# A change to a kernel

A Trainium2 kernel in raw Bass. Each change is traced through the code before it is run; then its result is given, and at the end why.

## The inputs

The reference program's inputs, by name, type and shape:

~~~text
x: float32 [8, 128, 256]
ctx_2048: float32 [8, 128, 256]
mask_BxS2_bk0: bool [8, 128]
mask_BxS2_ik0: int32 [8, 128]
g_xattn: float32 [2]
g_ffn: float32 [2]
L0_ffn_w1: float32 [1024, 256]
L0_ffn_w2: float32 [1024, 256]
L0_ffn_w3: float32 [256, 1024]
L1_xattn_Wq: float32 [256, 256]
L1_xattn_bq: float32 [256]
L1_xattn_Wk: float32 [256, 256]
L1_xattn_bk: float32 [256]
L1_xattn_Wv: float32 [256, 256]
L1_xattn_bv: float32 [256]
L1_xattn_Wo: float32 [256, 256]
L1_xattn_bo: float32 [256]
L1_xattn_ln_gamma: float32 [256]
L1_xattn_ln_beta: float32 [256]
L1_xattn_residual_scale: float32 []
L1_ffn_w_gate: float32 [1024, 256]
L1_ffn_w_up: float32 [1024, 256]
L1_ffn_w_down: float32 [256, 1024]
~~~

## The kernel

This version passes the check below. Parts that the changes do not touch are left out, as marked.

~~~python
import math
from contextlib import ExitStack
import concourse.bass as bass
from concourse import mybir
P = 128
NT = 8
D = 256
DC = D // P
FF = 1024
FC = FF // P
HALF = FF // 2
GS = 64
NH = 16
HD = D // NH
HB32 = 32
CT4 = P // HB32
HPC = P // HD
TG = 512
NG = NT * P // TG
TPG = TG // P
QB = 127.0
Q_EPS = 1e-5
LN_EPS = 1e-5
NEG = 1e30
MAGIC = 1.5 * 2.0 ** 23
CLIP = 50.0
EXP_HI = math.exp(CLIP)
EXP_LO = math.exp(-CLIP)
RES_MAX = 0.3
F32 = mybir.dt.float32
F32R = mybir.dt.float32r
U8 = mybir.dt.uint8
I32 = mybir.dt.int32
ALU = mybir.AluOpType
ACT = mybir.ActivationFunctionType
AX = mybir.AxisListType
def live(u):
    return 0 <= u < NT
def need(eng, sem, value):
    if value > 0:
        eng.wait_ge(sem, value)
def pipeline(step, lag=1):
    for t in range(NT + lag):
        step(t, t % 2)
def gated_block(nc, x, ctx, ctx_t, mask_b, mask_i, scalars, w0_in, w3_0, wqkvo, bq, bk, bv, bo,
                gamma, beta, w1_in, wd_1, ident_in, heads_in, out):
    with ExitStack() as stack:
        def sb(name, shape, dt=F32):
            return stack.enter_context(nc.sbuf_tensor(name, shape, dt))
        def sem(name):
            return stack.enter_context(nc.semaphore(name))
        X = sb("X", [P, NT, D])
        CTX = sb("CTX", [P, NT, D])
        CTXT = sb("CTXT", [P, DC, NT * P])
        MASK8 = sb("MASK8", [P, NT, P], U8)
        MASKS = sb("MASKS", [P, 2, NT, P])
        MASKF = MASKS[:, 0, :, :]
        MASKB = MASKS[:, 1, :, :]
        MASKI = sb("MASKI", [P, NT], I32)
        SC_HI = sb("SC_HI", [P, NT])
        GATES = sb("GATES", [P, 5])
        TANHG = sb("TANHG", [P, 4])
        VG = sb("VG", [P, NT])
        ident = sb("ident", [P, P])
        HM = sb("HM", [P, HPC])
        ONES = sb("ONES", [P, P])
        WARM = sb("WARM", [P, 1])
        MHALF = sb("MHALF", [P, 1])
        WRAW = sb("WRAW", [P, 3, DC * FF])
        SGN = sb("SGN", [P, 3, DC * FF], F32R)
        ABSP = sb("ABSP", [P, 3 * NT])
        ABSS = sb("ABSS", [P, 3])
        WSC = sb("WSC", [P, 3])
        WHI = sb("WHI", [P, 3, DC * FF], F32R)
        WLO = sb("WLO", [P, 3, DC * FF], F32R)
        WQK = sb("WQK", [P, 4, DC, D])
        BQ = sb("BQ", [P, DC])
        BK = sb("BK", [P, DC])
        BV = sb("BV", [P, D])
        BO = sb("BO", [P, D])
        GAM = sb("GAM", [P, D])
        BET = sb("BET", [P, D])
        RES = sb("RES", [P, 1])
        ST = sb("ST", [P, 2, 6])
        STA = sb("STA", [P, NT, 6])
        MVS = sb("MVS", [P, NT, 2])
        RSTD = sb("RSTD", [P, NT])
# ... lines 88 to 93 left out
        XH = sb("XH", [P, 2, D])
        HT = sb("HT", [P, 2, DC, P])
        SM = sb("SM", [P, 2, P])
        NMX = sb("NMX", [P, 2])
        EX = sb("EX", [P, 2, P])
        SUM = sb("SUM", [P, 2])
        RC = sb("RC", [P, 1])
        RR = sb("RR", [P, 1])
        ET = sb("ET", [P, 2, P])
        XSD = sb("XSD", [P, 2, 4])
        XR = sb("XR", [P, 4])
        XV = sb("XV", [P, D])
        XQ = sb("XQ", [P, 2, D])
        XQH = sb("XQH", [P, 2, DC, P], F32R)
        XQL = sb("XQL", [P, 2, DC, P], F32R)
        SIL = sb("SIL", [P, 2, HALF])
        HBQ = sb("HBQ", [P, 4, FF])
        HB = HBQ[:, 0:2, :]
        HSD = sb("HSD", [P, 2, FF // GS])
        HR = sb("HR", [P, 2, FF // GS])
        HQ = HBQ[:, 2:4, :]
        HQH = sb("HQH", [P, FC, P], F32R)
        HQL = sb("HQL", [P, FC, P], F32R)
        V1 = sb("V1", [P, 2, NH, HB32])
        SEL = sb("SEL", [P, 2 * CT4, HB32])
        SPREAD = sb("SPREAD", [P, 2 * DC, P])
        KTA = MASKS[:].rearrange("p a t n -> p (a t n)").rearrange("p (t c n) -> p t c n", t=NT,
                                                                    c=DC)
        VA = CTX
        PAR = sb("PAR", [P, 2])
        BQM = sb("BQM", [P, DC, 2])
        QM = sb("QM", [P, 2, DC, 2, P])
        PR = HBQ[:].rearrange("p (b a) n -> p b (a n)", b=2)
        RD = sb("RD", [P, P // 2])
        OT = sb("OT", [P, D])
        DL = sb("DL", [P, D])
        XD = sb("XD", [P, D])
        PV = sb("PV", [P, D])
        D1 = sb("D1", [P, D])
        D2 = sb("D2", [P, D])
        HTH = SGN[:, 0, :].rearrange("p (c n) -> p c n", c=DC)
        HTL = SGN[:, 1, :].rearrange("p (c n) -> p c n", c=DC)
        GUH = SGN[:, 2, 0:2 * TG].rearrange("p (b n) -> p b n", b=2)
        GUL = SGN[:, 2, 2 * TG:4 * TG].rearrange("p (b n) -> p b n", b=2)
        SG = WRAW[:, 2, 0:2 * TG].rearrange("p (b n) -> p b n", b=2)
        GU = WRAW[:, 2, 2 * TG:4 * TG].rearrange("p (b n) -> p b n", b=2)
        PB = [stack.enter_context(nc.psum_tensor(f"PB{i}", [P, 512], F32)) for i in range(8)]
        def sgn(m, c, a, b):
            return SGN[:, m, c * FF + a:c * FF + b]
        def sgn3(j):
            return SGN[:, 2, j * D:(j + 1) * D]
        def wcol(W, m, c, j):
            return W[:, m, c * FF + j * P:c * FF + (j + 1) * P]
        def wdown(W, j):
            return W[:, 2, j * D:(j + 1) * D]
        def down_bank(g, k):
            return PB[((4, 7), (5, 6))[g % 2][k // 2]][:, (k % 2) * D:(k % 2 + 1) * D]
        def flat(W):
            return W[:].rearrange("p m n -> p (m n)")
        def head_at(h):
            c, j, e = h // HPC, h % HPC // 2, h % 2
            return j * 4 * P + (2 * c + e) * P
        ld = {n: sem("ld_" + n) for n in ("x", "x2", "ctxt", "ctx", "mask", "small", "ident", "w0",
                                          "w3", "qk", "bias", "w1", "wd")}
        set_act, set_dve, set_pool = sem("set_act"), sem("set_dve"), sem("set_pool")
        set_a = sem("set_a")
# ... lines 160 to 165 left out
        x_done = sem("x_done")
        ln_done = sem("ln_done")
        xt_done = sem("xt_done")
        a_ht, a_sc, a_mk, a_mb, a_mx = (sem("a_" + n) for n in ("ht", "sc", "mk", "mb", "mx"))
        a_ex, a_te, a_et, a_ro, a_rc = (sem("a_" + n) for n in ("ex", "te", "et", "ro", "rc"))
        w_sgn, w_abs, w_abs1 = sem("w_sgn"), sem("w_abs"), sem("w_abs1")
        w_hi, w_lo = sem("w_hi"), sem("w_lo")
        wsum, wsc = sem("wsum"), sem("wsc")
        (b_xd, b_xq, b_xh, b_xl, b_gu, b_sil, b_h, b_am, b_sd, b_r, b_v, b_w, b_hq, b_ht, b_hh,
         b_hl, b_y) = (sem("b_" + n) for n in ("xd", "xq", "xh", "xl", "gu", "sil", "h", "am",
                                               "sd", "r", "v", "w", "hq", "ht", "hh", "hl", "y"))
# ... lines 177 to 188 left out
        def _(sp):
            for part, ts in (("x", slice(0, NT // 2)), ("x2", slice(NT // 2, NT))):
                sp.dma_start(X[:, ts, :], x.rearrange("t p d -> p t d")[:, ts, :]
                             ).then_inc(ld[part], 16)
            sp.dma_start(CTXT[:], ctx_t.rearrange("c p n -> p c n")).then_inc(ld["ctxt"], 16)
            sp.dma_start(CTX[:], ctx.rearrange("t p d -> p t d")).then_inc(ld["ctx"], 16)
            sp.dma_start(WRAW[:, 0:2, :].rearrange("p m (c n) -> p m c n", c=DC),
                         w0_in.rearrange("m c p n -> p m c n")).then_inc(ld["w0"], 16)
            sp.dma_start(WRAW[:, 2, :].rearrange("p (j n) -> p j n", j=FC),
                         w3_0.rearrange("j p n -> p j n")).then_inc(ld["w3"], 16)
            sp.dma_start(MASKI[:], mask_i).then_inc(ld["bias"], 16)
            for dst, src in ((BV[:], bv), (BO[:], bo), (GAM[:], gamma), (BET[:], beta)):
                sp.dma_start(dst, src.partition_broadcast(P)).then_inc(ld["bias"], 16)
            for dst, src in ((BQ[:], bq), (BK[:], bk), (HM[:], heads_in)):
                sp.dma_start(dst, src).then_inc(ld["bias"], 16)
            sp.dma_start(WQK[:], wqkvo.rearrange("m c p n -> p m c n")).then_inc(ld["qk"], 16)
            sp.wait_ge(w_sgn, NT)
            sp.wait_ge(w_abs, NT)
            sp.wait_ge(w_abs1, NT)
            sp.dma_start(WRAW[:, 0:2, :].rearrange("p m (c n) -> p m c n", c=DC),
                         w1_in.rearrange("m c p n -> p m c n")).then_inc(ld["w1"], 16)
            sp.dma_start(WRAW[:, 2, :].rearrange("p (j n) -> p j n", j=FC),
                         wd_1.rearrange("j p n -> p j n")).then_inc(ld["wd"], 16)
            o = out.rearrange("(i b) p d -> i p b d", b=2)
            for i in range(NT // 2):
                sp.wait_ge(x_done, 2 * i + 3 * NT + 2)
                sp.dma_start(o[i], X[:, 2 * i:2 * i + 2, :]).then_inc(stored, 16)
            sp.wait_ge(stored, 16 * NT // 2)
        @block.gpsimd
        def _(pool):
            nc.gpsimd.memset(MHALF[:], -0.5).then_inc(set_pool, 1)
            nc.gpsimd.memset(ONES[:], 1.0).then_inc(set_pool, 1)
            nc.gpsimd.memset(V1[:], 0.0).then_inc(set_pool, 1)
            nc.gpsimd.memset(SEL[:], 0.0).then_inc(set_pool, 1)
            pool.wait_ge(set_pool, 4)
            for r in range(2 * CT4):
                nc.gpsimd.memset(SEL[:, r, r:r + 1], 1.0).then_inc(set_pool, 1)
            nc.gpsimd.memset(SEL[:, 0, 2 * CT4:], 1.0).then_inc(set_pool, 1)
            def rstd(t, m):
                pool.wait_ge(ve_ready, m + 3)
                nc.gpsimd.tensor_tensor(RSTD[:, bass.ds(t, 1)], MVS[:, bass.ds(t, 1), 1],
                                        MHALF[:], ALU.pow).then_inc(rstd_ready, 1)
# ... lines 231 to 247 left out
            def halves(buf, p, half):
                return buf[:, p, half * HALF:(half + 1) * HALF].rearrange("p (g s) -> p g s",
                                                                          s=GS)
            def spread(buf, p, half):
                g = HALF // GS
                return buf[:, p, half * g:(half + 1) * g].unsqueeze(2).broadcast_to([P, g, GS])
            def scale_h(t, p, half):
                pool.wait_ge(b_r, 2 * t + half + 1)
                h = halves(HB, p, half)
                nc.gpsimd.tensor_tensor(h, h, spread(HR, p, half), ALU.mult).then_inc(b_v, 1)
            def quantised_h(t, p, half):
                need(pool, b_ht, 2 * t - 3 + half)
                pool.wait_ge(b_w, 4 * t + 2 * half + 2)
                nc.gpsimd.tensor_tensor(halves(HQ, p, half), halves(HB, p, half),
                                        spread(HSD, p, half), ALU.mult).then_inc(b_hq, 1)
            def w_lo_slice(t):
                pool.wait_ge(w_hi, t + 1)
                s = bass.ds(t * D, D)
                nc.gpsimd.tensor_tensor(WLO[:, :, s], WRAW[:, :, s],
                                        WHI[:, :, s].bitcast(F32), ALU.subtract
                                        ).then_inc(w_lo, 1)
            def step_b(t, p):
                if live(t - 1):
                    quantised_h(t - 1, 1 - p, 1)
                if live(t):
                    scale_h(t, p, 0)
                if live(t - 1):
                    w_lo_slice(t - 1)
                if live(t):
                    scale_h(t, p, 1)
                    quantised_h(t, p, 0)
                if live(t - 2):
                    rstd(t - 2, t - 2 + NT)
# ... lines 281 to 324 left out
        def _(dve):
            def stats_sum(t, p, m):
                dve.wait_ge(x_done, m + 1)
                nc.vector.bn_stats(ST[:, p, :], X[:, t, :]).then_inc(st_done, 1)
            def stats_mean(t, p, m):
                dve.wait_ge(st_done, m + 1)
                nc.vector.bn_aggr(MVS[:, t, :], ST[:, p, :]).then_inc(mv_ready, 1)
            def stats_eps(t, m):
                dve.wait_ge(mv_ready, m + 1)
                nc.vector.tensor_scalar(MVS[:, t, 1:2], MVS[:, t, 1:2], LN_EPS, None, ALU.add
                                        ).then_inc(ve_ready, 1)
            def stats(t, p, m):
                stats_sum(t, p, m)
                stats_mean(t, p, m)
                stats_eps(t, m)
            def norm(t, p, stage):
                n = t + stage * NT
                need(dve, xt_done, n - 1)
                if stage == 0:
                    dve.wait_ge(rstd_ready, 1 if t < NT // 2 else 2)
                else:
                    dve.wait_ge(rstd_ready, n - NT + 3)
                nc.vector.tensor_scalar(XH[:, p, :], X[:, t, :], MVS[:, bass.ds(t, 1), 0],
                                        RSTD[:, bass.ds(t, 1)], ALU.subtract, ALU.mult
                                        ).then_inc(ln_done, 1)
            for half in range(2):
                ts = range(half * NT // 2, (half + 1) * NT // 2)
                dve.wait_ge(ld[("x", "x2")[half]], 16)
                for t in ts:
                    nc.vector.bn_stats(STA[:, t, :], X[:, t, :]).then_inc(st_in, 1)
# ... lines 355 to 358 left out
                th = slice(ts[0], ts[-1] + 1)
                nc.vector.tensor_scalar(MVS[:, th, 1], MVS[:, th, 1], LN_EPS, None, ALU.add
                                        ).then_inc(ve_ready, 1)
            norm(0, 0, 0)
            norm(1, 1, 0)
            dve.wait_ge(ld["mask"], 16)
            nc.vector.tensor_copy(MASKF, MASK8[:]).then_inc(set_dve, 1)
            dve.wait_ge(set_dve, 1)
            nc.vector.tensor_scalar(MASKB, MASKF, -1.0, NEG, ALU.add, ALU.mult
                                    ).then_inc(set_dve, 1)
            nc.vector.tensor_reduce(VG[:], MASKF, AX.X, ALU.max).then_inc(set_dve, 1)
            dve.wait_ge(set_dve, 3)
            dve.wait_ge(set_act, 1)
            nc.vector.tensor_scalar(VG[:], VG[:], TANHG[:, 0:1], None, ALU.mult
                                    ).then_inc(set_a, 1)
            def step_a(t, p):
                if live(t):
                    dve.wait_ge(a_sc, t + 1)
                    need(dve, a_ex, t - 1)
                    nc.vector.scalar_tensor_tensor(
                        out=SM[:, p, :], in0=PB[2 + p][:, 0:P], scalar=1.0 / math.sqrt(D),
                        in1=MASKF[:, t, :], op0=ALU.mult, op1=ALU.mult).then_inc(a_mk, 1)
                if live(t - 1):
                    dve.wait_ge(a_ex, t)
                    nc.vector.reciprocal(RC[:], SUM[:, 1 - p:2 - p]).then_inc(a_rc, 1)
                if live(t):
                    dve.wait_ge(a_mk, t + 1)
                    nc.vector.tensor_tensor(SM[:, p, :], SM[:, p, :], MASKB[:, t, :], ALU.add
                                            ).then_inc(a_mb, 1)
                if live(t - 1):
                    dve.wait_ge(a_rc, 2 * t - 1)
                    nc.vector.tensor_tensor(RR[:], RC[:], VG[:, bass.ds(t - 1, 1)], ALU.mult
                                            ).then_inc(a_rc, 1)
                if live(t):
                    dve.wait_ge(a_mb, t + 1)
                    nc.vector.tensor_reduce(NMX[:, p:p + 1], SM[:, p, :], AX.X, ALU.max,
                                            negate=True).then_inc(a_mx, 1)
                if live(t + 2):
                    norm(t + 2, p, 0)
                if live(t - 1):
                    dve.wait_ge(a_rc, 2 * t)
                    dve.wait_ge(a_ro, t)
                    nc.vector.scalar_tensor_tensor(
                        out=X[:, t - 1, :], in0=PB[7 - p][:, 0:D], scalar=RR[:],
                        in1=X[:, t - 1, :], op0=ALU.mult, op1=ALU.add).then_inc(x_done, 1)
                if live(t - 2):
                    stats_mean(t - 2, p, t - 2)
                if live(t - 1):
                    stats_sum(t - 1, 1 - p, t - 1)
                if live(t - 2):
                    stats_eps(t - 2, t - 2)
                if t == 1:
                    dve.wait_ge(ld["w0"], 16)
                if live(t - 2):
                    nc.vector.tensor_reduce(ABSP[:, bass.ds(t - 2, 1)],
                                            WRAW[:, 0, bass.ds((t - 2) * D, D)], AX.X, ALU.add,
                                            apply_absolute_value=True).then_inc(w_abs1, 1)
            dve.wait_ge(set_a, 1)
            pipeline(step_a, lag=0)
            x_groups = [P, D // GS, GS]
            def x_view(buf):
                return buf.rearrange("p (g s) -> p g s", s=GS)
            def x_absmax(t, p):
                dve.wait_ge(ln_done, t + NT + 1)
                nc.vector.tensor_reduce(XSD[:, p, :], x_view(XH[:, p, :]), AX.X, ALU.max,
                                        apply_absolute_value=True).then_inc(b_xd, 1)
            def x_step(t, p):
                dve.wait_ge(b_xd, 5 * t + 1)
                nc.vector.tensor_scalar(XSD[:, p, :], XSD[:, p, :], Q_EPS, 1.0 / QB, ALU.max,
                                        ALU.mult).then_inc(b_xd, 1)
            def x_recip(t, p):
                dve.wait_ge(b_xd, 5 * t + 2)
                nc.vector.reciprocal(XR[:], XSD[:, p, :]).then_inc(b_xd, 1)
            def x_scale(t, p):
                dve.wait_ge(b_xd, 5 * t + 3)
                nc.vector.tensor_tensor(x_view(XV[:]), x_view(XH[:, p, :]),
                                        XR[:].unsqueeze(2).broadcast_to(x_groups), ALU.mult
                                        ).then_inc(b_xd, 1)
            def x_round(t, p):
                dve.wait_ge(b_xd, 5 * t + 4)
                nc.vector.tensor_scalar(XV[:], XV[:], MAGIC, -MAGIC, ALU.add, ALU.add
                                        ).then_inc(b_xd, 1)
            def x_quantised(t, p):
                dve.wait_ge(b_xd, 5 * t + 5)
                nc.vector.tensor_tensor(x_view(XQ[:, p, :]), x_view(XV[:]),
                                        XSD[:, p, :].unsqueeze(2).broadcast_to(x_groups),
                                        ALU.mult).then_inc(b_xq, 1)
            def quant_x(t, p):
                norm(t, p, 1)
                x_absmax(t, p)
                x_step(t, p)
                x_recip(t, p)
                x_scale(t, p)
                x_round(t, p)
                x_quantised(t, p)
# ... lines 454 to 463 left out
            def h_part(p, half):
                return HB[:, p, half * HALF:(half + 1) * HALF]
            def h_groups(half):
                return slice(half * HALF // GS, (half + 1) * HALF // GS)
# ... lines 468 to 480 left out
            def h_step(t, p, half):
                dve.wait_ge(b_am, 2 * t + half + 1)
                nc.vector.tensor_scalar(HSD[:, p, h_groups(half)], HSD[:, p, h_groups(half)],
                                        Q_EPS, 1.0 / QB, ALU.max, ALU.mult).then_inc(b_sd, 1)
            def h_recip(t, p, half):
                dve.wait_ge(b_sd, 2 * t + half + 1)
                nc.vector.reciprocal(HR[:, p, h_groups(half)], HSD[:, p, h_groups(half)]
                                     ).then_inc(b_r, 1)
            def update_b(u, p):
                dve.wait_ge(b_y, 2 * u + 2)
                nc.vector.scalar_tensor_tensor(
                    out=X[:, u, :], in0=PB[7][:, 0:D], scalar=WSC[:, 2:3], in1=X[:, u, :],
                    op0=ALU.mult, op1=ALU.add).then_inc(x_done, 1)
            def lo_h(u, k):
                dve.wait_ge(b_hh, 2 * u + k + 1)
                js = slice(4 * k, 4 * k + 4)
                nc.vector.tensor_tensor(HQL[:, js, :].rearrange("p c n -> p (c n)"), PB[5 + k][:],
                                        HQH[:, js, :].rearrange("p c n -> p (c n)").bitcast(F32),
                                        ALU.subtract).then_inc(b_hl, 1)
            def step_b(t, p):
                u, pu = t + 1, 1 - p
                quant = live(u) and not (t == 0)
                if quant:
                    norm(u, pu, 1)
                    x_absmax(u, pu)
                    x_step(u, pu)
                h_product(t, p, 0)
                if quant:
                    x_recip(u, pu)
                h_absmax(t, p, 0)
                if quant:
                    x_scale(u, pu)
                h_step(t, p, 0)
                if quant:
                    x_round(u, pu)
                h_recip(t, p, 0)
                if quant:
                    x_quantised(u, pu)
                if live(t - 1):
                    lo_h(t - 1, 0)
                if t == 0:
                    lo_x(1, 1)
                h_product(t, p, 1)
                if live(t - 2):
                    update_b(t - 2, p)
                h_absmax(t, p, 1)
                if live(t - 2):
                    stats_sum(t - 2, p, t - 2 + NT)
                h_step(t, p, 1)
                if live(t - 2):
                    stats_mean(t - 2, p, t - 2 + NT)
                h_recip(t, p, 1)
                if quant:
                    lo_x(u, pu)
                if live(t - 2):
                    stats_eps(t - 2, t - 2 + NT)
                if live(t - 1):
                    lo_h(t - 1, 1)
            dve.wait_ge(w_abs1, NT)
            dve.wait_ge(w_abs, NT)
            nc.vector.tensor_reduce(ABSS[:], ABSP[:].rearrange("p (m n) -> p m n", m=3), AX.X,
                                    ALU.add).then_inc(wsum, 1)
            dve.wait_ge(ld["bias"], 16 * 8)
            n0 = 3
            nc.vector.tensor_reduce(PAR[:], HM[:].rearrange("p (j e) -> p e j", e=2), AX.X,
                                    ALU.add).then_inc(set_q, 1)
            dve.wait_ge(set_q, 1)
            nc.vector.tensor_tensor(BQM[:], BQ[:].unsqueeze(2).broadcast_to([P, DC, 2]),
                                    PAR[:].unsqueeze(1).broadcast_to([P, DC, 2]), ALU.mult
                                    ).then_inc(set_q, 1)
            nc.vector.tensor_scalar(SC_HI[:], MASKI[:], 0.5, None, ALU.is_gt).then_inc(set_dve, 1)
            nc.vector.tensor_scalar(RES[:], GATES[:, 4:5], 0.0, RES_MAX, ALU.max, ALU.min
                                    ).then_inc(set_dve, 1)
            dve.wait_ge(set_dve, n0 + 2)
            nc.vector.tensor_scalar(SC_HI[:], SC_HI[:], EXP_HI, EXP_LO, ALU.mult, ALU.max
                                    ).then_inc(set_dve, 1)
            nc.vector.tensor_scalar(BO[:], BO[:], RES[:], None, ALU.mult).then_inc(set_dve, 1)
            nc.vector.tensor_scalar(GAM[:], GAM[:], TANHG[:, 1:2], None, ALU.mult
                                    ).then_inc(set_dve, 1)
            nc.vector.tensor_scalar(BET[:], BET[:], TANHG[:, 1:2], None, ALU.mult
                                    ).then_inc(set_c, 1)
            dve.wait_ge(set_dve, n0 + 5)
            quant_x(1, 1)
            dve.wait_ge(wsum, 2)
            nc.vector.tensor_scalar(WSC[:], PB[5][:, 0:3], 1.0 / (D * FF), None, ALU.mult
                                    ).then_inc(wsc, 1)
            dve.wait_ge(wsc, 1)
            nc.vector.tensor_scalar(WSC[:, 2:3], WSC[:, 2:3], TANHG[:, 2:3], None, ALU.mult
                                    ).then_inc(wsc, 1)
            dve.wait_ge(wsc, 2)
            pipeline(step_b, lag=0)
            norm(0, 0, 2)
            norm(1, 1, 2)
# ... lines 574 to 579 left out
            def gu_d(n):
                b = n % 2
                dve.wait_ge(d_sil, n + 1)
                nc.vector.tensor_tensor(GU[:, b, :], SG[:, b, :], PB[2 * b + 1][:], ALU.mult
                                        ).then_inc(d_g, 1)
# ... lines 585 to 651 left out
            def update_d(g):
                for k in range(TPG):
                    t = TPG * g + k
                    if k == 0:
                        dve.wait_ge(d_sum, g + 1)
                    if k == 2:
                        dve.wait_ge(d_dn, FC * (g + 1))
                    nc.vector.scalar_tensor_tensor(
                        out=X[:, t, :], in0=down_bank(g, k), scalar=TANHG[:, 3:4],
                        in1=X[:, t, :], op0=ALU.mult, op1=ALU.add).then_inc(x_done, 1)
            for n in range(2, NG * FC):
                gu_d(n)
# ... lines 664 to 672 left out
            update_d(NG - 1)
        @block.scalar
        def _(act):
            act.dma_start(ident[:], ident_in).then_inc(ld["ident"], 16)
            act.dma_start(MASK8[:], mask_b.partition_broadcast(P)).then_inc(ld["mask"], 16)
            act.dma_start(GATES[:], scalars.partition_broadcast(P)).then_inc(ld["small"], 16)
            act.wait_ge(ld["small"], 16)
            nc.scalar.activation(TANHG[:], GATES[:, 0:4], ACT.Tanh).then_inc(set_act, 1)
            def warm(func):
                nc.scalar.activation(WARM[:], TANHG[:, 0:1], func).then_inc(set_act, 1)
                warm.count += 1
                act.wait_ge(set_act, warm.count)
            warm.count = 1
            def copy_ht(t, p, bank, ready, used, done, base=0):
                act.wait_ge(ready, t + base + 1)
                need(act, used, t - 1)
                nc.scalar.copy(HT[:, p, :, :].rearrange("p c n -> p (c n)"), PB[bank][:, 0:D]
                               ).then_inc(done, 1)
            def sign_slice(t):
                s = bass.ds(t * 3 * D, 3 * D)
                nc.scalar.activation(flat(SGN)[:, s], flat(WRAW)[:, s], ACT.Sign
                                     ).then_inc(w_sgn, 1)
            def abs_slice(t):
                for k in range(2):
                    chunk = 2 * t + k
                    s = bass.ds((NT + chunk) * D, D)
                    mm = nc.scalar.activation(flat(WHI)[:, s], flat(WRAW)[:, s], ACT.Abs,
                                              accum_out=ABSP[:, bass.ds(NT + chunk, 1)])
                mm.then_inc(w_abs, 1)
            def step_a(t, p):
                if live(t):
                    act.wait_ge(a_mx, t + 1)
                    need(act, a_te, t - 1)
                    need(act, a_rc, 2 * t - 2)
                    nc.scalar.activation(EX[:, p, :], SM[:, p, :], ACT.Exp,
                                         bias=NMX[:, p:p + 1], accum_out=SUM[:, p:p + 1]
                                         ).then_inc(a_ex, 1)
                    act.wait_ge(a_te, t + 1)
                    need(act, a_ro, t - 1)
                    nc.scalar.copy(ET[:, p, :], PB[4 + p][:, 0:P]).then_inc(a_et, 1)
                if live(t + 2):
                    copy_ht(t + 2, p, p, xt_done, a_sc, a_ht)
                if t == 1:
                    act.wait_ge(ld["w0"], 16)
                if t == 2:
                    act.wait_ge(ld["w3"], 16)
                if live(t - 1):
                    sign_slice(t - 1)
                    abs_slice(t - 1)
            copy_ht(0, 0, 0, xt_done, a_sc, a_ht)
            copy_ht(1, 1, 1, xt_done, a_sc, a_ht)
            pipeline(step_a, lag=0)
            sign_slice(NT - 1)
            def hi_x(t, p):
                act.wait_ge(xt_done, t + NT + 1)
                need(act, b_gu, 2 * (t - 1))
                nc.scalar.copy(XQH[:, p, :, :].rearrange("p c n -> p (c n)"), PB[4][:, 0:D]
                               ).then_inc(b_xh, 1)
            def kv_out(t):
                act.wait_ge(c_kv, t + 1)
                for c in range(DC):
                    nc.scalar.activation(KTA[:, bass.ds(t, 1), c, :],
                                         PB[5][:, c * P:(c + 1) * P].unsqueeze(1),
                                         ACT.Identity, bias=BK[:, c:c + 1]).then_inc(c_kt, 1)
                nc.scalar.copy(VA[:, bass.ds(t, 1), :], PB[5][:, D:2 * D].unsqueeze(1)
                               ).then_inc(c_va, 1)
            def hi_slice(t):
                if t == 0:
                    act.wait_ge(ld["w1"], 16)
                    act.wait_ge(ld["wd"], 16)
                s = bass.ds(t * D, D)
                nc.scalar.copy(WHI[:, :, s], WRAW[:, :, s]).then_inc(w_hi, 1)
# ... lines 745 to 754 left out
            def silu(t, half):
                act.wait_ge(b_gu, 2 * t + half + 1)
                need(act, b_h, 2 * t + half - 1)
                nc.scalar.activation(SIL[:, half, :], PB[2 * half][:], ACT.Silu,
                                     scale=WSC[:, 0:1]).then_inc(b_sil, 1)
            def round_h(t, p, half):
                h = HB[:, p, half * HALF:(half + 1) * HALF]
                act.wait_ge(b_v, 2 * t + half + 1)
                nc.scalar.activation(h, h, ACT.Copy, bias=MAGIC).then_inc(b_w, 1)
                act.wait_ge(b_w, 4 * t + 2 * half + 1)
                nc.scalar.activation(h, h, ACT.Copy, bias=-MAGIC).then_inc(b_w, 1)
            def hi_h(u, k):
                act.wait_ge(b_ht, 2 * u + k + 1)
                need(act, b_y, 2 * u + k - 1)
                nc.scalar.copy(HQH[:, 4 * k:4 * k + 4, :].rearrange("p c n -> p (c n)"),
                               PB[5 + k][:]).then_inc(b_hh, 1)
            def step_b(t, p):
                if live(t):
                    silu(t, 0)
                if live(t - 1):
                    round_h(t - 1, 1 - p, 1)
                    hi_h(t - 1, 0)
                if live(t):
                    if t == 0:
                        hi_x(1, 1)
                    silu(t, 1)
                if live(t + 1) and not (t == 0):
                    hi_x(t + 1, 1 - p)
                if live(t):
                    round_h(t, p, 0)
                if live(t - 1):
                    hi_h(t - 1, 1)
                if live(t):
                    kv_out(t)
                    hi_slice(t)
            hi_x(0, 0)
            abs_slice(NT - 1)
            warm(ACT.Silu)
            act.wait_ge(ld["bias"], 16 * 8)
            act.wait_ge(a_mb, NT)
            act.wait_ge(wsc, 2)
            pipeline(step_b, lag=0)
            copy_ht(0, 0, 4, xt_done, c_q, c_ht, 2 * NT)
            round_h(NT - 1, 1, 1)
# ... lines 799 to 801 left out
            def hi_d(u):
                act.wait_ge(d_t, u + 1)
                nc.scalar.copy(HTH[:, :, bass.ds(u * P, P)],
                               PB[6][:, D:2 * D].rearrange("p (c n) -> p c n", c=DC)
                               ).then_inc(d_hh, 1)
            def exp_c(t, p, b):
                act.wait_ge(c_s, 4 * t + b + 1)
                need(act, c_pv, t - 1)
                nc.scalar.activation(PR[:, p, b * 512:(b + 1) * 512], PB[b][:], ACT.Exp,
                                     scale=1.0 / math.sqrt(HD)).then_inc(c_ex, 1)
            def values_out(u):
                act.wait_ge(c_pv, u + 1)
                need(act, c_o, u)
                nc.scalar.copy(PV[:], PB[6][:, 0:D]).then_inc(c_pc, 1)
            def centred(u):
                act.wait_ge(c_of, u + 1)
                need(act, c_d2, u)
                nc.scalar.activation(D1[:], DL[:], ACT.Identity, bias=OFF2[:], scale=RSTD2[:]
                                     ).then_inc(c_d1, 1)
# ... lines 821 to 842 left out
            def silu_d(n):
                b = n % 2
                act.wait_ge(d_gu, n + 1)
                nc.scalar.activation(SG[:, b, :], PB[2 * b][:], ACT.Silu).then_inc(d_sil, 1)
            def hi_gu(n):
                act.wait_ge(d_g, n + 1)
                nc.scalar.copy(GUH[:, n % 2, :], GU[:, n % 2, :]).then_inc(d_gh, 1)
# ... lines 850 to 861 left out
                    centred(NT - 1)
        @block.tensor
        def _(pe):
            pe.wait_ge(ld["ident"], 16)
            pe.wait_ge(set_pool, 2 * CT4 + 5)
            def transpose_x(src, bank, done):
                for c in range(DC):
                    mm = nc.tensor.transpose(PB[bank][:, c * P:(c + 1) * P],
                                             src[:, c * P:(c + 1) * P], ident[:])
                mm.then_inc(done, 1)
            def xt_a(t, p):
                pe.wait_ge(ln_done, t + 1)
                need(pe, a_ht, t - 1)
                transpose_x(XH[:, p, :], p, xt_done)
            def scores_a(t, p):
                pe.wait_ge(a_ht, t + 1)
                need(pe, a_mk, t - 1)
                for c in range(DC):
# ... lines 880 to 883 left out
            def step_a(t, p):
                if live(t + 1):
                    scores_a(t + 1, 1 - p)
                if live(t):
                    pe.wait_ge(a_ex, t + 1)
                    need(pe, a_et, t - 1)
                    nc.tensor.transpose(PB[4 + p][:, 0:P], EX[:, p, :], ident[:]
                                        ).then_inc(a_te, 1)
                if live(t + 2):
                    xt_a(t + 2, p)
                if live(t):
                    pe.wait_ge(a_et, t + 1)
                    need(pe, x_done, t - 1)
                    nc.tensor.matmul(PB[6 + p][:, 0:D], ET[:, p, :], CTX[:, t, :],
                                     start=True, stop=True).then_inc(a_ro, 1)
# ... lines 899 to 904 left out
            def transpose_xq(t, p):
                pe.wait_ge(b_xq, t + 1)
                need(pe, b_xl, t)
                transpose_x(XQ[:, p, :], 4, xt_done)
            def gate_up(t, p, half):
                need(pe, b_h, 2 * t + half - 1)
                a, b = half * HALF, (half + 1) * HALF
                for m in range(2):
                    for c in range(DC):
                        for k, part in enumerate((XQH, XQL)):
                            mm = nc.tensor.matmul(
                                PB[2 * half + m][:], part[:, p, c, :], sgn(m, c, a, b),
                                start=(c == 0 and k == 0), stop=(c == DC - 1 and k == 1))
                mm.then_inc(b_gu, 1)
            def down_b(u, k):
                if k == 0:
                    need(pe, x_done, u + NT)
                pe.wait_ge(b_hl, 2 * u + k + 1)
                for j in range(4 * k, 4 * k + 4):
                    for i, part in enumerate((HQH, HQL)):
                        mm = nc.tensor.matmul(PB[7][:, 0:D], part[:, j, :], sgn3(j),
                                              start=(j == 0 and i == 0),
                                              stop=(j == FC - 1 and i == 1))
                mm.then_inc(b_y, 1)
# ... lines 929 to 951 left out
            def step_b(t, p):
                if live(t):
                    pe.wait_ge(b_xl, t + 1)
                    gate_up(t, p, 0)
                if t == 0:
                    pe.wait_ge(wsum, 1)
                    nc.tensor.matmul(PB[5][:, 0:3], ONES[:], ABSS[:], start=True, stop=True
                                     ).then_inc(wsum, 1)
                    pe.wait_ge(wsc, 1)
                if live(t - 1):
                    transpose_hq(t - 1, 1 - p, 0)
                if live(t - 2):
                    down_b(t - 2, 1)
                if t == 0:
                    transpose_xq(1, 1)
                if live(t):
                    gate_up(t, p, 1)
                if live(t + 1) and not (t == 0):
                    transpose_xq(t + 1, 1 - p)
                if live(t - 1):
                    transpose_hq(t - 1, 1 - p, 1)
                if live(t):
                    kv(t, p)
                if live(t - 1):
                    down_b(t - 1, 0)
# ... lines 977 to 982 left out
            def xt_c(t, p):
                pe.wait_ge(ln_done, t + 1 + 2 * NT)
                need(pe, c_qm, 4 * t)
                transpose_x(XH[:, p, :], 4, xt_done)
# ... lines 987 to 1133 left out
def kernel(**inputs):
# ... lines 1135 to 1139 left out
    args = [nc.dram_tensor(n, a.shape, mybir.dt.from_np(a.dtype), kind="ExternalInput").ap()
            for n, a in arrays.items()]
    out = nc.dram_tensor("out_dram", (NT, P, D), F32, kind="ExternalOutput").ap()
# ... lines 1143 to 1147 left out
    def up(w):
        return w.T.reshape(DC, P, w.shape[0])
    def down(w):
        return w.T.reshape(FC, P, D)
# ... lines 1152 to 1175 left out
~~~

## The check

Each version is built for the chip and then run in the instruction-level simulator with its race detector on. The run must end, and the outputs must be finite and agree with the reference within bounds. A version can fail by a data race, a semaphore race, a deadlock, NaN or inf, wrong values, a read of memory that it has not written, or a refusal by the build. The simulator fills memory that was never written with NaN and refuses most reads of bytes that still belong to an earlier tile.

## Change 1, to the kernel above

~~~diff
--- before.py
+++ after.py
@@ -27,6 +27,7 @@
 EXP_HI = math.exp(CLIP)
 EXP_LO = math.exp(-CLIP)
 RES_MAX = 0.3
+WARMUPS = 14
 F32 = mybir.dt.float32
 F32R = mybir.dt.float32r
 U8 = mybir.dt.uint8
@@ -68,7 +69,7 @@
         MHALF = sb("MHALF", [P, 1])
         WRAW = sb("WRAW", [P, 3, DC * FF])
         SGN = sb("SGN", [P, 3, DC * FF], F32R)
-        ABSP = sb("ABSP", [P, 3 * NT])
+        ABSP = sb("ABSP", [P, NT + 6])
         ABSS = sb("ABSS", [P, 3])
         WSC = sb("WSC", [P, 3])
         WHI = sb("WHI", [P, 3, DC * FF], F32R)
@@ -153,7 +154,7 @@
         def head_at(h):
             c, j, e = h // HPC, h % HPC // 2, h % 2
             return j * 4 * P + (2 * c + e) * P
-        ld = {n: sem("ld_" + n) for n in ("x", "x2", "ctxt", "ctx", "mask", "small", "ident", "w0",
+        ld = {n: sem("ld_" + n) for n in ("x", "x2", "ctxt", "ctx", "mask", "small", "ident", "w0", "w0b",
                                           "w3", "qk", "bias", "w1", "wd")}
         set_act, set_dve, set_pool = sem("set_act"), sem("set_dve"), sem("set_pool")
         set_a = sem("set_a")
@@ -166,11 +167,11 @@
         x_done = sem("x_done")
         ln_done = sem("ln_done")
         xt_done = sem("xt_done")
-        a_ht, a_sc, a_mk, a_mb, a_mx = (sem("a_" + n) for n in ("ht", "sc", "mk", "mb", "mx"))
+        a_ht, a_sc, a_mk, a_mx = (sem("a_" + n) for n in ("ht", "sc", "mk", "mx"))
         a_ex, a_te, a_et, a_ro, a_rc = (sem("a_" + n) for n in ("ex", "te", "et", "ro", "rc"))
         w_sgn, w_abs, w_abs1 = sem("w_sgn"), sem("w_abs"), sem("w_abs1")
         w_hi, w_lo = sem("w_hi"), sem("w_lo")
-        wsum, wsc = sem("wsum"), sem("wsc")
+        wsum, wsc, wsum3, wsc3 = sem("wsum"), sem("wsc"), sem("wsum3"), sem("wsc3")
         (b_xd, b_xq, b_xh, b_xl, b_gu, b_sil, b_h, b_am, b_sd, b_r, b_v, b_w, b_hq, b_ht, b_hh,
          b_hl, b_y) = (sem("b_" + n) for n in ("xd", "xq", "xh", "xl", "gu", "sil", "h", "am",
                                                "sd", "r", "v", "w", "hq", "ht", "hh", "hl", "y"))
@@ -192,8 +193,10 @@
                              ).then_inc(ld[part], 16)
             sp.dma_start(CTXT[:], ctx_t.rearrange("c p n -> p c n")).then_inc(ld["ctxt"], 16)
             sp.dma_start(CTX[:], ctx.rearrange("t p d -> p t d")).then_inc(ld["ctx"], 16)
-            sp.dma_start(WRAW[:, 0:2, :].rearrange("p m (c n) -> p m c n", c=DC),
-                         w0_in.rearrange("m c p n -> p m c n")).then_inc(ld["w0"], 16)
+            for m in range(2):
+                sp.dma_start(WRAW[:, m, :].rearrange("p (c n) -> p c n", c=DC),
+                             w0_in.rearrange("m c p n -> p m c n")[:, m, :, :]
+                             ).then_inc(ld[("w0", "w0b")[m]], 16)
             sp.dma_start(WRAW[:, 2, :].rearrange("p (j n) -> p j n", j=FC),
                          w3_0.rearrange("j p n -> p j n")).then_inc(ld["w3"], 16)
             sp.dma_start(MASKI[:], mask_i).then_inc(ld["bias"], 16)
@@ -203,10 +206,12 @@
                 sp.dma_start(dst, src).then_inc(ld["bias"], 16)
             sp.dma_start(WQK[:], wqkvo.rearrange("m c p n -> p m c n")).then_inc(ld["qk"], 16)
             sp.wait_ge(w_sgn, NT)
-            sp.wait_ge(w_abs, NT)
+            sp.wait_ge(w_abs, 4)
             sp.wait_ge(w_abs1, NT)
             sp.dma_start(WRAW[:, 0:2, :].rearrange("p m (c n) -> p m c n", c=DC),
                          w1_in.rearrange("m c p n -> p m c n")).then_inc(ld["w1"], 16)
+            sp.wait_ge(w_sgn, NT + 2)
+            sp.wait_ge(w_abs, 6)
             sp.dma_start(WRAW[:, 2, :].rearrange("p (j n) -> p j n", j=FC),
                          wd_1.rearrange("j p n -> p j n")).then_inc(ld["wd"], 16)
             o = out.rearrange("(i b) p d -> i p b d", b=2)
@@ -359,38 +364,37 @@
                 th = slice(ts[0], ts[-1] + 1)
                 nc.vector.tensor_scalar(MVS[:, th, 1], MVS[:, th, 1], LN_EPS, None, ALU.add
                                         ).then_inc(ve_ready, 1)
-            norm(0, 0, 0)
-            norm(1, 1, 0)
-            dve.wait_ge(ld["mask"], 16)
-            nc.vector.tensor_copy(MASKF, MASK8[:]).then_inc(set_dve, 1)
-            dve.wait_ge(set_dve, 1)
-            nc.vector.tensor_scalar(MASKB, MASKF, -1.0, NEG, ALU.add, ALU.mult
-                                    ).then_inc(set_dve, 1)
-            nc.vector.tensor_reduce(VG[:], MASKF, AX.X, ALU.max).then_inc(set_dve, 1)
-            dve.wait_ge(set_dve, 3)
-            dve.wait_ge(set_act, 1)
-            nc.vector.tensor_scalar(VG[:], VG[:], TANHG[:, 0:1], None, ALU.mult
-                                    ).then_inc(set_a, 1)
+                if half == 0:
+                    norm(0, 0, 0)
+                    norm(1, 1, 0)
+                    dve.wait_ge(ld["mask"], 16)
+                    nc.vector.tensor_scalar(MASKB, MASK8[:], -1.0, NEG, ALU.add, ALU.mult
+                                            ).then_inc(set_dve, 1)
+            def valid_gate():
+                dve.wait_ge(set_dve, 1)
+                nc.vector.tensor_reduce(VG[:], MASKB, AX.X, ALU.max).then_inc(set_dve, 1)
+                dve.wait_ge(set_dve, 2)
+                dve.wait_ge(set_act, 1)
+                nc.vector.tensor_scalar(VG[:], VG[:], -0.5, TANHG[:, 0:1], ALU.is_gt, ALU.mult
+                                        ).then_inc(set_a, 1)
             def step_a(t, p):
                 if live(t):
                     dve.wait_ge(a_sc, t + 1)
                     need(dve, a_ex, t - 1)
                     nc.vector.scalar_tensor_tensor(
                         out=SM[:, p, :], in0=PB[2 + p][:, 0:P], scalar=1.0 / math.sqrt(D),
-                        in1=MASKF[:, t, :], op0=ALU.mult, op1=ALU.mult).then_inc(a_mk, 1)
+                        in1=MASKB[:, t, :], op0=ALU.mult, op1=ALU.add).then_inc(a_mk, 1)
                 if live(t - 1):
                     dve.wait_ge(a_ex, t)
                     nc.vector.reciprocal(RC[:], SUM[:, 1 - p:2 - p]).then_inc(a_rc, 1)
-                if live(t):
-                    dve.wait_ge(a_mk, t + 1)
-                    nc.vector.tensor_tensor(SM[:, p, :], SM[:, p, :], MASKB[:, t, :], ALU.add
-                                            ).then_inc(a_mb, 1)
                 if live(t - 1):
                     dve.wait_ge(a_rc, 2 * t - 1)
+                    if t == 1:
+                        dve.wait_ge(set_a, 1)
                     nc.vector.tensor_tensor(RR[:], RC[:], VG[:, bass.ds(t - 1, 1)], ALU.mult
                                             ).then_inc(a_rc, 1)
                 if live(t):
-                    dve.wait_ge(a_mb, t + 1)
+                    dve.wait_ge(a_mk, t + 1)
                     nc.vector.tensor_reduce(NMX[:, p:p + 1], SM[:, p, :], AX.X, ALU.max,
                                             negate=True).then_inc(a_mx, 1)
                 if live(t + 2):
@@ -407,13 +411,15 @@
                     stats_sum(t - 1, 1 - p, t - 1)
                 if live(t - 2):
                     stats_eps(t - 2, t - 2)
-                if t == 1:
+                if t == 0:
+                    valid_gate()
+                if t == 3:
                     dve.wait_ge(ld["w0"], 16)
-                if live(t - 2):
-                    nc.vector.tensor_reduce(ABSP[:, bass.ds(t - 2, 1)],
-                                            WRAW[:, 0, bass.ds((t - 2) * D, D)], AX.X, ALU.add,
-                                            apply_absolute_value=True).then_inc(w_abs1, 1)
-            dve.wait_ge(set_a, 1)
+                for k in {3: (0, 1), 4: (2, 3), 5: (4, 5), 6: (6,), 7: (7,)}.get(t, ()):
+                    nc.vector.tensor_reduce(ABSP[:, k:k + 1], WRAW[:, 0, k * D:(k + 1) * D],
+                                            AX.X, ALU.add, apply_absolute_value=True
+                                            ).then_inc(w_abs1, 1)
+            dve.wait_ge(set_dve, 1)
             pipeline(step_a, lag=0)
             x_groups = [P, D // GS, GS]
             def x_view(buf):
@@ -497,6 +503,10 @@
                 nc.vector.tensor_tensor(HQL[:, js, :].rearrange("p c n -> p (c n)"), PB[5 + k][:],
                                         HQH[:, js, :].rearrange("p c n -> p (c n)").bitcast(F32),
                                         ALU.subtract).then_inc(b_hl, 1)
+            def down_scale():
+                dve.wait_ge(wsum3, 2)
+                nc.vector.tensor_scalar(WSC[:, 2:3], PB[7][:, D:D + 1], 1.0 / (D * FF),
+                                        TANHG[:, 2:3], ALU.mult, ALU.mult).then_inc(wsc3, 1)
             def step_b(t, p):
                 u, pu = t + 1, 1 - p
                 quant = live(u) and not (t == 0)
@@ -536,12 +546,19 @@
                     stats_eps(t - 2, t - 2 + NT)
                 if live(t - 1):
                     lo_h(t - 1, 1)
+                if t == 0:
+                    dve.wait_ge(w_abs, 6)
+                    nc.vector.tensor_reduce(ABSS[:, 2:3], ABSP[:, NT + 4:NT + 6], AX.X, ALU.add
+                                            ).then_inc(wsum3, 1)
+                if t == 1:
+                    down_scale()
             dve.wait_ge(w_abs1, NT)
-            dve.wait_ge(w_abs, NT)
-            nc.vector.tensor_reduce(ABSS[:], ABSP[:].rearrange("p (m n) -> p m n", m=3), AX.X,
-                                    ALU.add).then_inc(wsum, 1)
+            dve.wait_ge(w_abs, 4)
+            nc.vector.tensor_reduce(ABSS[:, 0:1], ABSP[:, 0:NT], AX.X, ALU.add).then_inc(wsum, 1)
+            nc.vector.tensor_reduce(ABSS[:, 1:2], ABSP[:, NT:NT + 4], AX.X, ALU.add
+                                    ).then_inc(wsum, 1)
             dve.wait_ge(ld["bias"], 16 * 8)
-            n0 = 3
+            n0 = 2
             nc.vector.tensor_reduce(PAR[:], HM[:].rearrange("p (j e) -> p e j", e=2), AX.X,
                                     ALU.add).then_inc(set_q, 1)
             dve.wait_ge(set_q, 1)
@@ -561,13 +578,10 @@
                                     ).then_inc(set_c, 1)
             dve.wait_ge(set_dve, n0 + 5)
             quant_x(1, 1)
-            dve.wait_ge(wsum, 2)
-            nc.vector.tensor_scalar(WSC[:], PB[5][:, 0:3], 1.0 / (D * FF), None, ALU.mult
+            dve.wait_ge(wsum, 3)
+            nc.vector.tensor_scalar(WSC[:, 0:2], PB[5][:, 0:2], 1.0 / (D * FF), None, ALU.mult
                                     ).then_inc(wsc, 1)
             dve.wait_ge(wsc, 1)
-            nc.vector.tensor_scalar(WSC[:, 2:3], WSC[:, 2:3], TANHG[:, 2:3], None, ALU.mult
-                                    ).then_inc(wsc, 1)
-            dve.wait_ge(wsc, 2)
             pipeline(step_b, lag=0)
             norm(0, 0, 2)
             norm(1, 1, 2)
@@ -673,9 +687,9 @@
             update_d(NG - 1)
         @block.scalar
         def _(act):
+            act.dma_start(GATES[:], scalars.partition_broadcast(P)).then_inc(ld["small"], 16)
+            act.dma_start(MASK8[:], mask_b.partition_broadcast(P)).then_inc(ld["mask"], 16)
             act.dma_start(ident[:], ident_in).then_inc(ld["ident"], 16)
-            act.dma_start(MASK8[:], mask_b.partition_broadcast(P)).then_inc(ld["mask"], 16)
-            act.dma_start(GATES[:], scalars.partition_broadcast(P)).then_inc(ld["small"], 16)
             act.wait_ge(ld["small"], 16)
             nc.scalar.activation(TANHG[:], GATES[:, 0:4], ACT.Tanh).then_inc(set_act, 1)
             def warm(func):
@@ -688,17 +702,23 @@
                 need(act, used, t - 1)
                 nc.scalar.copy(HT[:, p, :, :].rearrange("p c n -> p (c n)"), PB[bank][:, 0:D]
                                ).then_inc(done, 1)
-            def sign_slice(t):
-                s = bass.ds(t * 3 * D, 3 * D)
+            def sign_slice(k):
+                s = bass.ds(k * 2 * D, 2 * D)
                 nc.scalar.activation(flat(SGN)[:, s], flat(WRAW)[:, s], ACT.Sign
                                      ).then_inc(w_sgn, 1)
-            def abs_slice(t):
-                for k in range(2):
-                    chunk = 2 * t + k
-                    s = bass.ds((NT + chunk) * D, D)
-                    mm = nc.scalar.activation(flat(WHI)[:, s], flat(WRAW)[:, s], ACT.Abs,
-                                              accum_out=ABSP[:, bass.ds(NT + chunk, 1)])
-                mm.then_inc(w_abs, 1)
+            def abs_slice(k):
+                s = bass.ds(DC * FF + k * 2 * D, 2 * D)
+                nc.scalar.activation(flat(WHI)[:, s], flat(WRAW)[:, s], ACT.Abs,
+                                     accum_out=ABSP[:, NT + k:NT + k + 1]).then_inc(w_abs, 1)
+            def sign_w3(k):
+                if k == 0:
+                    act.wait_ge(ld["w3"], 16)
+                s = slice(k * FF, (k + 1) * FF)
+                nc.scalar.activation(SGN[:, 2, s], WRAW[:, 2, s], ACT.Sign).then_inc(w_sgn, 1)
+            def abs_w3(k):
+                s = slice(k * FF, (k + 1) * FF)
+                nc.scalar.activation(WHI[:, 2, s], WRAW[:, 2, s], ACT.Abs,
+                                     accum_out=ABSP[:, NT + 4 + k:NT + 5 + k]).then_inc(w_abs, 1)
             def step_a(t, p):
                 if live(t):
                     act.wait_ge(a_mx, t + 1)
@@ -712,13 +732,15 @@
                     nc.scalar.copy(ET[:, p, :], PB[4 + p][:, 0:P]).then_inc(a_et, 1)
                 if live(t + 2):
                     copy_ht(t + 2, p, p, xt_done, a_sc, a_ht)
-                if t == 1:
+                if t == 3:
                     act.wait_ge(ld["w0"], 16)
-                if t == 2:
-                    act.wait_ge(ld["w3"], 16)
-                if live(t - 1):
+                    for k in range(3):
+                        sign_slice(k)
+                if t == 4:
+                    act.wait_ge(ld["w0b"], 16)
+                if t >= 4:
                     sign_slice(t - 1)
-                    abs_slice(t - 1)
+                    abs_slice(t - 4)
             copy_ht(0, 0, 0, xt_done, a_sc, a_ht)
             copy_ht(1, 1, 1, xt_done, a_sc, a_ht)
             pipeline(step_a, lag=0)
@@ -776,8 +798,12 @@
                     hi_h(t - 1, 0)
                 if live(t):
                     if t == 0:
+                        sign_w3(1)
                         hi_x(1, 1)
                     silu(t, 1)
+                if t == 0:
+                    abs_w3(0)
+                    abs_w3(1)
                 if live(t + 1) and not (t == 0):
                     hi_x(t + 1, 1 - p)
                 if live(t):
@@ -788,11 +814,11 @@
                     kv_out(t)
                     hi_slice(t)
             hi_x(0, 0)
-            abs_slice(NT - 1)
             warm(ACT.Silu)
+            sign_w3(0)
             act.wait_ge(ld["bias"], 16 * 8)
-            act.wait_ge(a_mb, NT)
-            act.wait_ge(wsc, 2)
+            act.wait_ge(a_mk, NT)
+            act.wait_ge(wsc, 1)
             pipeline(step_b, lag=0)
             copy_ht(0, 0, 4, xt_done, c_q, c_ht, 2 * NT)
             round_h(NT - 1, 1, 1)
@@ -862,6 +888,9 @@
                     centred(NT - 1)
         @block.tensor
         def _(pe):
+            pe.wait_ge(set_pool, 2)
+            for _ in range(WARMUPS):
+                nc.tensor.matmul(PB[7][:, 0:P], ONES[:], ONES[:], start=True, stop=True)
             pe.wait_ge(ld["ident"], 16)
             pe.wait_ge(set_pool, 2 * CT4 + 5)
             def transpose_x(src, bank, done):
@@ -917,6 +946,9 @@
                                 start=(c == 0 and k == 0), stop=(c == DC - 1 and k == 1))
                 mm.then_inc(b_gu, 1)
             def down_b(u, k):
+                if u == 0 and k == 0:
+                    pe.wait_ge(w_sgn, NT + 2)
+                    pe.wait_ge(wsc3, 1)
                 if k == 0:
                     need(pe, x_done, u + NT)
                 pe.wait_ge(b_hl, 2 * u + k + 1)
@@ -953,9 +985,13 @@
                 if live(t):
                     pe.wait_ge(b_xl, t + 1)
                     gate_up(t, p, 0)
+                if t == 1:
+                    pe.wait_ge(wsum3, 1)
+                    nc.tensor.matmul(PB[7][:, D:D + 1], ONES[:], ABSS[:, 2:3], start=True,
+                                     stop=True).then_inc(wsum3, 1)
                 if t == 0:
-                    pe.wait_ge(wsum, 1)
-                    nc.tensor.matmul(PB[5][:, 0:3], ONES[:], ABSS[:], start=True, stop=True
+                    pe.wait_ge(wsum, 2)
+                    nc.tensor.matmul(PB[5][:, 0:2], ONES[:], ABSS[:, 0:2], start=True, stop=True
                                      ).then_inc(wsum, 1)
                     pe.wait_ge(wsc, 1)
                 if live(t - 1):
~~~

### Trace

1. Hunks in order:
   - `WARMUPS = 14`.
   - `ABSP` goes from 24 to `NT + 6` = 14 columns.
   - Semaphores `ld["w0b"]`, `wsum3`, `wsc3` appear and `a_mb` goes.
   - SP splits the first weight load per matrix, `w1` waits `w_abs` 4, and `wd` waits `w_sgn` 10 and `w_abs` 6.
   - DVE: norms 0 and 1 move into half 0; `MASKB` comes straight from `MASK8`; `valid_gate` makes `VG`; the score op adds `MASKB`; `ABSP` reduces move to t = 3..7; `down_scale` is new; `ABSS` is made in three pieces; `n0` is 2; `WSC` is written in two places.
   - ACT: DMA order changes, sign/abs slices are 512 wide, `sign_w3`/`abs_w3` are new, waits become `a_mk` and `wsc` 1.
   - PE: 14 matmuls into `PB[7]`, waits in `down_b`, one column matmul into `PB[7][:, D:D + 1]`, and a two-column one into `PB[5]`.

2. Early norms. Before half 1, `norm(0, 0, 0)` waits `rstd_ready` 1. Could that need the second half's statistics? Half 0 has already issued its `ve_ready` increment, and the `1 if t < NT // 2 else 2` in `norm` ties value 1 to the first half. The Pool lines for it are left out. `need(dve, xt_done, n - 1)` gives -1 and 0, so no PE wait arises.

3. Mask arithmetic. `MASKB` = (mask-1)*1e30, so 0 or -1e30. The old score was s*mask + MASKB and the new one is s + MASKB. A valid key gives the same s; a masked key gives -1e30 because s is absorbed in fp32. A fully masked row still has all -1e30, so Exp sees 0. `VG` takes max(MASKB): 0 > -0.5 gives 1, -1e30 gives 0, then times `TANHG[:, 0:1]`. The U8 input of the tensor_scalar is converted to fp32 as the former copy did. Values agree.

4. Waits of the mask block. `MASKB` raises `set_dve` to 1, and `dve.wait_ge(set_dve, 1)` stands before the pipeline, covering the first read at t = 0. `valid_gate` runs at the end of t = 0: the reduce makes `set_dve` 2, that is waited along with `set_act` 1, and `set_a` becomes 1. The first `RR` at t = 1 waits `set_a` 1. Later counts: SC_HI 3, RES 4 (wait n0+2 = 4), SC_HI 5, BO 6, GAM 7 (wait n0+5 = 7). These match. Waits on `set_dve` by other engines, if any, are in lines left out.

5. The removed `a_mb` instruction. NMX now waits `a_mk` t+1, the producer of `SM`. The score write keeps `need(dve, a_ex, t - 1)`, so exp of t-2 has finished with that `SM` and `NMX` slot. `RR` keeps `a_rc` 2t-1. `KTA` overwrites all of `MASKS`: ACT waits `a_mk` NT, the eighth and last score read. The `valid_gate` reduce was waited by DVE through `set_dve` 2 long before that.

6. Weight slices. `sign_slice` covers 512 columns, four per matrix. ACT t = 3 waits `w0` and does slices 0, 1, 2 (columns 0..1535 of matrix 0). At t = 4 it waits `w0b` and does 3; t = 5..7 do 4..6; `sign_slice(NT - 1)` does 7. Total `w_sgn` 8. `abs_slice` at t = 4..7 gets k = 0..3, offset 2048 + 512k, all matrix 1, columns 8..11 of `ABSP`, `w_abs` 4. DVE takes matrix 0 in pieces (0,1), (2,3), (4,5), 6, 7: eight increments at t = 3..7, after `w0`. Any trip at t ≥ 8 in lines left out gets an empty tuple from `.get(t, ())`.

7. `WRAW` reuse. `w1` overwrites matrices 0 and 1 after `w_sgn` 8, `w_abs` 4 and `w_abs1` 8: every reader of them. `wd` overwrites matrix 2 after `w_sgn` 10 and `w_abs` 6: `sign_w3(0)`, `sign_w3(1)`, `abs_w3(0)`, `abs_w3(1)`, columns 12 and 13. `sign_w3(0)` waits `ld["w3"]` first. The Abs scratch in `WHI[:, 2]` meets `hi_slice(0)` later; that one waits `ld["wd"]`, which follows `w_abs` 6, so the write order is closed.

8. Is there a cycle through ACT at t = 0? `hi_slice(0)` waits for `wd`, which needs `abs_w3(1)`, earlier on the same queue. `abs_w3` follows `silu(0, 1)`, needing `gate_up(0, 1)`. PE reaches it after `wsum` 2, `wsc` 1 and `transpose_xq(1, 1)`. DVE supplies `wsum` 1 and 2, quantises tile 1, waits `wsum` 3 from the PE matmul, then raises `wsc` 1. Its step 0 needs `hi_x(1, 1)` and `silu(0, 1)`, both before `abs_w3`. No cycle here.

9. Scales 0 and 1. `ABSS[:, 0:1]` sums columns 0..7, `ABSS[:, 1:2]` columns 8..11. The matmul waits for both and writes `PB[5][:, 0:2]`; DVE writes `WSC[:, 0:2]`, waited by ACT and DVE as `wsc` 1. Column 2 of `ABSS` is written later, so the matmul must not read it; its operand is `ABSS[:, 0:2]`.

10. Scale 2. DVE ends step 0 with `wait_ge(w_abs, 6)` and writes `ABSS[:, 2:3]`, `wsum3` 1. PE at t = 1 waits that after `gate_up(1, 0)` and multiplies into `PB[7]` column 256, `wsum3` 2. `down_scale` at the end of DVE step 1 waits 2, reads one PSUM input, writes `WSC[:, 2:3]`, `wsc3` 1. An immediate and a [P, 1] pointer together are scalar operands of the Vector engine as the Trainium skill's VectorE page describes them.

11. Does `pe.wait_ge(wsc3, 1)` in `down_b(0, 0)` stall for ever? It is last in PE step 1. DVE step 1 before `down_scale` needs `gate_up(1, 1)`, `transpose_xq(2, 0)` and both halves of `transpose_hq(0, ...)`, all issued by PE before it. `update_b` begins only at t = 2. `hi_h(0, 0)` and `hi_h(0, 1)` have `b_y` needs of -1 and 0. So DVE reaches `down_scale`.

12. `update_b(0)` reads `WSC[:, 2:3]` with no `wsc3` wait on DVE. The Trainium skill's VectorE page says queue order does not make such a read safe. It waits `b_y` 2, however, from `down_b(0, 1)`, which PE issues after passing `wsc3` 1; the chain closes the read.

13. `PB[7]` sharing. The column matmul has start=True, and on the skill's PSUM page that clears accumulation bits of the whole bank. The down group opens only at `down_b(0, 0)`, later on PE, after `wsc3`; no group is open at t = 1. DVE's read of column 256 ends before `wsc3`, so no bank conflict with that group. The step A readers of `PB[7]` precede `wsum3` 1 on DVE and were followed by waits on `x_done` in the normalisation chain.

14. Warm-up matmuls wait `set_pool` 2, and `ONES` is the second Pool memset; only Pool raises that semaphore, from its FIFO queue. They write `PB[7][:, 0:P]`, 512 bytes, fp32, complete groups, with no other engine in that bank until `a_ro`. Step A's matmul there is a later start=True on PE, whose writes land in issue order.

15. `sgn3` readers: `down_b(0, 0)` waits `w_sgn` 10, covering both late halves of `SGN[:, 2]`. Gate and up read matrices 0 and 1, complete at `w_sgn` 8; ACT issues slice 7 before `hi_x(0, 0)`. Any explicit PE wait is left out.

16. Weighing: no fault appears in the printed lines. The riskiest access is the late `WSC[:, 2:3]`, closed by `pe.wait_ge(wsc3, 1)` and the `b_y` wait in `update_b`. Residual doubt lies with unseen waits on `set_dve` and the Pool startup. The forecast is a pass.

Verdict before the run: it passes the check (chance of passing: 84 in 100).

### Result

The version passed the check. It also gave the right result on a Trainium2 chip.

## Why change 1 passed

A near version failed with a semaphore race:

~~~text
SemaphoreRace: DVE (I-480) waits for semaphore $107 ld_w0 >= 16, which can be met by SP (I-56) (incremented it to 16) and also by SP (I-57) (incremented it to 32): on hardware the wait may pass after either.
~~~

From that version to this one:

~~~diff
--- before.py
+++ after.py
@@ -155,5 +155,5 @@
             c, j, e = h // HPC, h % HPC // 2, h % 2
             return j * 4 * P + (2 * c + e) * P
-        ld = {n: sem("ld_" + n) for n in ("x", "x2", "ctxt", "ctx", "mask", "small", "ident", "w0",
+        ld = {n: sem("ld_" + n) for n in ("x", "x2", "ctxt", "ctx", "mask", "small", "ident", "w0", "w0b",
                                           "w3", "qk", "bias", "w1", "wd")}
         set_act, set_dve, set_pool = sem("set_act"), sem("set_dve"), sem("set_pool")
@@ -197,5 +197,5 @@
                 sp.dma_start(WRAW[:, m, :].rearrange("p (c n) -> p c n", c=DC),
                              w0_in.rearrange("m c p n -> p m c n")[:, m, :, :]
-                             ).then_inc(ld["w0"], 16)
+                             ).then_inc(ld[("w0", "w0b")[m]], 16)
             sp.dma_start(WRAW[:, 2, :].rearrange("p (j n) -> p j n", j=FC),
                          w3_0.rearrange("j p n -> p j n")).then_inc(ld["w3"], 16)
@@ -738,5 +738,5 @@
                         sign_slice(k)
                 if t == 4:
-                    act.wait_ge(ld["w0"], 32)
+                    act.wait_ge(ld["w0b"], 16)
                 if t >= 4:
                     sign_slice(t - 1)
~~~

The easiest place to break was the split of one weight load into two DMAs. DVE at `if t == 3: dve.wait_ge(ld["w0"], 16)` reads `WRAW[:, 0, ...]` for `ABSP`, and ACT at t = 3 waits the same value before three sign slices of matrix 0. Only the m = 0 transfer may meet that value. The line that keeps it right is `.then_inc(ld[("w0", "w0b")[m]], 16)`, with `act.wait_ge(ld["w0b"], 16)` at t = 4 before `sign_slice(3)`, the last of matrix 0, and `abs_slice(0)`, the first read of matrix 1.

In the near version both transfers raised `ld["w0"]` and ACT waited 32. The message names DVE I-480, waiting `ld_w0 >= 16`, and SP I-56 and I-57 as either able to meet it; these are likely the t = 3 wait and the m = 0 and m = 1 loads.

The checker's rule comes from the message: a wait that different increments can meet is a race, unless the increment it does not count is ordered after the wait or after the increments it counts. Here SP issues both loads with no wait between them, so neither order holds. The Trainium skill's DMA page gives the chip side: engines finish independently, and two DMAs in flight on one semaphore can fill the count before the first has landed. A chip run of the near version: not run. The single load in the original kernel had one increment on `w0`, so its wait was unambiguous.

The trace in hindsight. The forecast was right. Step 6 carries the deciding place: it pairs `w0` with slices 0, 1, 2 and `w0b` with the rest. It never asks whether one semaphore for both loads would be ambiguous, so the reason is only implied, and step 16 names `WSC[:, 2:3]` as the riskiest access instead. Steps 2, 4, 8, 11 and 15 rest partly on left-out lines: the Pool's first statistics, other waits on `set_dve`, and the bodies of `lo_x`, `transpose_hq` and `kv`. The passing run settles the doubts about `set_dve` and Pool startup for the checker; the separate chip run gave the right result.

To carry over. When one DMA is split in two and a consumer waits for the first part alone, check that the two parts raise different semaphores, or that the second part's increment is ordered after the first's or after the wait, since otherwise the first threshold on a shared one can be met by either transfer.
